# A change to a kernel

A Trainium2 kernel in raw Bass. Each change is traced through the code before it is run; then its result is given, and at the end why.

## The inputs

From the reference program:

~~~python
kernel_name = 'mk_sandwich_d1_jaxref_r2_9a5a61'
~~~

The reference program's inputs, by name, type and shape:

~~~text
L0_attn_x: float32 [2, 4096, 512]
L0_attn_w_qkv: float32 [1536, 512]
L0_attn_w_proj: float32 [512, 512]
L0_attn_b_proj: float32 [512]
L0_ffn_Wq: float32 [512, 512]
L0_ffn_Wk: float32 [512, 512]
L0_ffn_Wv: float32 [512, 512]
L0_ffn_Wqa: float32 [512, 64]
L0_ffn_Wqb: float32 [64, 512]
L0_ffn_Wka: float32 [512, 64]
L0_ffn_Wkb: float32 [64, 512]
L0_ffn_Wg1a: float32 [512, 16]
L0_ffn_Wg1b: float32 [16, 512]
L0_ffn_bg1: float32 [512]
L0_ffn_Wg2a: float32 [512, 16]
L0_ffn_Wg2b: float32 [16, 512]
L0_ffn_bg2: float32 [512]
L0_ffn_We: float32 [512, 4]
L0_ffn_Wga: float32 [512, 64]
L0_ffn_Wgb: float32 [64, 512]
L0_ffn_norm_w: float32 [64]
L0_ffn_Wo: float32 [512, 512]
~~~

## The kernel

This version passes the check below. Parts that the changes do not touch are left out, as marked.

~~~python
import concourse.bass as bass
from concourse import mybir
from contextlib import ExitStack
BATCH, SEQ, C = 2, 4096, 512
P = 128
KT = C // P
TILES = SEQ // P
GT = 4
GROUPS = TILES // GT
H1, D1 = 16, 32
H2, D2 = 8, 64
PAIRS = H2 // 2
# ... lines 13 to 21 left out
W_SCALE = 64.0
QZ_SCALE = 64.0
TINY = 1e-30
LS_SCALE = 16.0
S_SCALE = 8.0
REGION2 = 13056
ACT_SET_LN_EXP = 6
CONSTS = {}
# ... lines 30 to 37 left out
def sandwich_kernel(nc, x_d, wqkv_d, wproj_d, bproj_d, wb_d, wl_d, ws_d, wo_d, nw_d, consts_d, out_d):
    f32, f16 = mybir.dt.float32, mybir.dt.float16
    ALU = mybir.AluOpType
# ... lines 41 to 47 stand in the diff
    q_g = q_d.rearrange("(g t) p c -> g t p c", t=GT)
# ... lines 49 to 55 stand in the diff
        ws = sb("ws", 2, 5, C, dt=f16)
        wo = sb("wo", 2, KT, C, dt=f16)
        nw = sb("nw", 1)
        cst = sb("cst", N_CONSTS)
        zero_eps = sb("zero_eps", 1)
        eps_scaled = sb("eps_scaled", 1)
        ident16 = sb("ident16", P, dt=f16)
        def const(name):
            a, b = CONSTS[name]
            return cst[:, a:b]
# ... lines 66 to 72 stand in the diff
        kden = sb("kden", KT, P)
        region = sb("region", REGION)
        region2 = sb("region2", REGION2)
        cursor = [0, 0]
        def cut(*shape, own=0, dt=f32):
            n = 1
            for k in shape:
                n *= k
            words = n // 2 if dt == f16 else n
            a = (region, region2)[own][:, cursor[own]:cursor[own] + words]
            cursor[own] += words
            if dt == f16:
                a = a.bitcast(f16)
            if len(shape) == 1:
# ... lines 87 to 102 stand in the diff
        xnT, qz16 = cut(2, KT, P, dt=f16), cut(2, KT, P, dt=f16)
        logit_s, lowf = cut(4), cut(2, P)
        low = cut(4, P, dt=f16)
        gch = cut(3 * C)
        logsig = cut(3, C)
# ... lines 108 to 116 left out
        state = cut(PAIRS, PATHS, P, own=1)
        carry = cut(PAIRS, PATHS, D2, own=1)
        sil, x1 = cut(2, C, own=1), cut(2, C, own=1)
        loaded_at = cursor[1]
        xb, qb, ob = cut(2, C, own=1), cut(2, KT, P, own=1), cut(2, C, own=1)
# ... lines 122 to 133 stand in the diff
        osq = qz = og
        same_c, same_d = sb("same_c", P), sb("same_d", P, dt=f16)
        ones16 = sb("ones16", P, dt=f16)
        centred16, halves16 = sb("centred16", P, dt=f16), sb("halves16", 2, dt=f16)
        mb = sb("mb", NEXP, P)
        lab_i = sb("lab_i", P, dt=f16)
        z = sb("z", P)
        st = sb("st", 3, 6)
# ... lines 142 to 149 stand in the diff
        oms, oln, ors = sb("oms", H2), sb("oln", H2), sb("ors", H2)
        psum = ctx.enter_context(nc.psum_tensor("psum", [P, 8, 512], f32))
        bank = [psum[:, i, :] for i in range(8)]
        bank16 = [x.bitcast(f16) for x in bank]
        sems = {}
        def S(name):
            if name not in sems:
# ... lines 157 to 173 stand in the diff
                S(name)
        def cur(n):
            return n + 2
        def prev(n):
            return n + 1
        def loads(n, p):
            return (n - p) * 8 + 16
        def wait_alone(eng, sem, value):
            eng.wait_ge(sem, value)
            eng.nop(nofuse=True)
        def whole(ap):
            return ap.rearrange("p a b -> p (a b)")
        def batches(eng):
            return eng.Fori(0, BATCH)
# ... lines 188 to 195 stand in the diff
                    sp.dma_start(q_g[bass.ds(g, 1), t, :, :].rearrange("a p c -> (a p) c"),
                                 q4[:, t, :, :].rearrange("p a b -> p (a b)")).then_inc(S("q4_out"), 16)
            def load(j, p):
                sp.dma_start(xb[:, p, :], x_p[bass.ds(j, 1), p, :, :].rearrange("a p c -> (a p) c")).then_inc(S(f"xb{p}_in"), 16)
                sp.dma_start(qb[:, p, :, :].rearrange("p a b -> p (a b)"),
                             q_p[bass.ds(j, 1), p, :, :].rearrange("a p c -> (a p) c")).then_inc(S(f"qb{p}_in"), 16)
            def store(j, p):
                wait_alone(sp, S("out_ok"), cur(j * 2 + p))
# ... lines 204 to 222 stand in the diff
                for p in range(2):
                    load(j0, p)
                with sp.Fori(b * (TILES // 2) + 1, b * (TILES // 2) + TILES // 2) as j:
                    for p in range(2):
                        wait_alone(sp, S("x1_ok"), j * 2 + p)
                        wait_alone(sp, S("qz_ok"), j * 2 + p)
                        load(j, p)
                        store(j - 1, p)
            for p in range(2):
                wait_alone(sp, S(f"out{p}"), BATCH * (TILES // 2 * 16) + 1)
        @block.tensor
        def _(pe):
            mm = nc.tensor.matmul
# ... lines 236 to 238 left out
            def mm3(out, lhs, rhs, start, stop):
                mm(out, lhs(0), rhs(0), start=start, stop=False)
                mm(out, lhs(0), rhs(1), start=False, stop=False)
                return mm(out, lhs(1), rhs(0), start=False, stop=stop)
            def den(n, p, back=False):
                pe.wait_ge(S(f"qb{p}_in"), loads(n, p))
                if back:
                    pe.wait_ge(S("on_ok"), prev(n - 1))
# ... lines 247 to 264 left out
            def xn_transpose(n):
                pe.wait_ge(S("xn_ok"), cur(n))
                for g in range(KT):
                    for part in range(2):
                        at = (part * KT + g) * P
# ... lines 270 to 297 left out
            def wide(n, where, w0, done):
                for g in range(KT):
                    last = mm3(bank[where], lambda x: xnT[:, x, g, :], lambda x: wb[:, x, g, w0:w0 + C], g == 0, g == KT - 1)
                last.then_inc(S(done), 1)
# ... lines 302 to 383 left out
            def og_transpose(n, ahead):
# ... lines 385 to 387 left out
                for g in range(KT):
                    for part in range(2):
                        at = (part * KT + g) * P
# ... lines 391 to 397 left out
            def step(n, p, front=True, back=True, ahead=True):
# ... lines 399 to 429 left out
                if ahead:
                    bc(n + 1)
                if back:
                    out_mm(m)
# ... lines 434 to 501 stand in the diff
                den(n0, 0)
                bc(n0, ahead=False)
                pe.wait_ge(S("mix_ok"), b * 2 + 2)
                step(n0, 0, back=False)
                with pe.Fori(b * TILES + 1, b * TILES + TILES - 1, 2) as n:
# ... lines 507 to 511 left out
        def _(act):
            ac = nc.scalar.activation
            act.add_instruction(mybir.InstLoadActFuncSet(name=nc.get_next_instruction_name(), act_func_set_id=ACT_SET_LN_EXP,
                                                         ins=[], outs=[]))
# ... lines 516 to 523 stand in the diff
                ac(lnv[:, k, :], mv[:, k, 1:2], ACT.Ln, bias=eps[:, :]).then_inc(S(f"lnv{k}_ok"), 1)
                act.wait_ge(S(f"lnv{k}_ok"), n + 1)
                ac(rstd[:, k, :], lnv[:, k, :], ACT.Exp, scale=-0.5).then_inc(S(f"rstd{k}"), 1)
            def to_cols(n, dst, where, k, done):
                act.wait_ge(S("tr_pe"), n * 4 + 2 + k)
                ac(dst.rearrange("p a b -> p (a b)"), bank[where], ACT.Copy).then_inc(S(done), 1)
# ... lines 530 to 533 left out
            def front_low(n):
                act.wait_ge(S("t_pe"), cur(n))
                act.wait_ge(S("q1_pe"), prev(n))
                ac(xnT.rearrange("p x a b -> p (x a b)"), bank16[7], ACT.Copy).then_inc(S("xnT_ok"), 1)
                act.wait_ge(S("low_pe"), cur(n))
                act.wait_ge(S("low_ok"), prev(n))
                ac(lowf[:, 0, :], bank[7][:, 0:P], ACT.Identity, bias=one_rows, scale=1.0 / (W_SCALE * S_SCALE))
                ac(lowf[:, 1, :], bank[7][:, P:2 * P], ACT.Copy, scale=1.0 / (W_SCALE * S_SCALE)).then_inc(S("low1_ok"), 1)
                ac(logit_s, bank[7][:, 2 * P:2 * P + NEXP], ACT.Copy, scale=1.0 / W_SCALE).then_inc(S("low0_ok"), 1)
                act.wait_ge(S("ldiff_ok"), n + 1)
                ac(lexp[:, :], ldiff[:, :], ACT.Exp, accum_out=lsum[:, :]).then_inc(S("lexp_ok"), 1)
            def front_gates(n, part):
                if part == 1:
                    act.wait_ge(S("abs_ok"), cur(n))
                    ac(gch, gch, ACT.Exp, scale=-1.0).then_inc(S("ex_ok"), 1)
# ... lines 549 to 554 left out
            def front_sig(n):
                act.wait_ge(S("ls_ok"), cur(n))
                ac(ls16[:, 0].rearrange("p a b -> p (a b)"), logsig[:, 0:2, :].rearrange("p a b -> p (a b)"), ACT.Copy,
                   scale=LS_SCALE).then_inc(S("lsh_ok"), 1)
# ... lines 559 to 575 left out
            def front_exs(n, p):
                act.wait_ge(S("sum_pe"), cur(n))
                act.wait_ge(S("state_ok"), prev(n))
                ac(exs[:, p, :, :, :].rearrange("p a b c -> p (a b c)"), bank[5][:, 0:PAIRS * 10], ACT.Exp,
                   scale=1.0 / LS_SCALE).then_inc(S("exs_ok"), 1)
# ... lines 581 to 604 left out
            def step(n, p, front=True, back=True):
# ... lines 606 to 627 left out
                    front_exps(n)
                    front_exs(n, p)
# ... lines 630 to 678 stand in the diff
                step(n0, 0, back=False)
                with act.Fori(b * TILES + 1, b * TILES + TILES - 1, 2) as n:
                    step(n, 1)
                    step(n + 1, 0)
                step(n0 + TILES - 1, 1)
                step(n0 + TILES, 0, front=False)
                for p in range(2):
                    wait_alone(act, S("out_ok"), cur(n0 + TILES - 2 + p))
# ... lines 687 to 689 left out
        def _(pool):
            for name in CREDITS["gpsimd"]:
                pool.sem_inc(S(name), 1)
            pool.wait_ge(S("setup"), 1)
            pool.nop(nofuse=True)
# ... lines 695 to 721 stand in the diff
                pool.wait_ge(S("state_ok"), cur(n))
                pool.wait_ge(S("inter_pe"), prev(n))
                for e in range(NEXP):
                    last = nc.gpsimd.tensor_tensor(qm[:, e, :, :], q2T, mb[:, e, :].unsqueeze(1).to_broadcast([P, PAIRS, P]), ALU.mult)
                last.then_inc(S("qm_ok"), 1)
            def back_am(n):
                pool.wait_ge(S("am2_ok"), cur(n))
                pool.wait_ge(S("am1_ok"), cur(n))
                nc.gpsimd.tensor_tensor(am1[:, :, :, :], am1[:, :, :, :], am2[:, :, :, :], ALU.add).then_inc(S("am_ok"), 1)
            def front_vm(n):
                pool.wait_ge(S("v_ok"), cur(n))
                pool.wait_ge(S("hm_ok"), cur(n))
                wait_alone(pool, S("u_pe"), prev(n))
                for e in range(NEXP):
                    last = nc.gpsimd.tensor_scalar(vm[:, e, :], v, m4[:, e:e + 1], 1.0, ALU.mult, ALU.mult)
                last.then_inc(S("vm_ok"), 1)
            def front_k2(n):
                pool.wait_ge(S("kfac_ok"), n + 1)
                nc.gpsimd.tensor_tensor(kd.rearrange("p (h d) -> p h d", h=H2), kd.rearrange("p (h d) -> p h d", h=H2),
                                        kfac[:, :].unsqueeze(2).to_broadcast([P, H2, D2]), ALU.mult).then_inc(S("kr_ok"), 1)
                pool.wait_ge(S("e2_ok"), cur(n))
                pool.wait_ge(S("kr_ok"), cur(n))
                nc.gpsimd.tensor_tensor(k2g, kd, em2, ALU.mult).then_inc(S("k2g_ok"), 1)
            def front_state(n):
                pool.wait_ge(S("decay_ok"), n + 1)
                pool.wait_ge(S("inter_pe"), prev(n))
                pool.wait_ge(S("carry_ok"), prev(n))
                pool.wait_ge(S("vm_ok"), cur(n))
                for odd, done in ((0, "state_half"), (1, "state_ok")):
# ... lines 751 to 753 left out
                    nc.gpsimd.tensor_tensor(state[h, :, :, h], carry[h, :, :, :],
                                            decay[h, :, :].unsqueeze(3).to_broadcast([D2, PAIRS, PATHS, D2]),
                                            ALU.mult).then_inc(S(done), 1)
            def step(n, p, front=True, back=True):
                if back:
                    back_qm(n - 1)
                    back_am(n - 1)
                if front:
# ... lines 762 to 771 stand in the diff
                    step(n, 1)
                    step(n + 1, 0)
                step(n0 + TILES - 1, 1)
                step(n0 + TILES, 0, front=False)
        @block.vector
        def _(dve):
# ... lines 778 to 780 left out
            ve.memset(zero_eps[:, :], EPS)
            ve.memset(eps_scaled[:, :], EPS * W_SCALE * W_SCALE)
            ve.memset(z[:, :], 0.0)
            ve.memset(exs[:, :, :, :, :], 1.0)
            ve.memset(mv[:, :, :], 1.0)
# ... lines 786 to 797 stand in the diff
            def heads(ap):
                return ap.rearrange("p (h d) -> p h d", h=H2)
            def wide(ap, n):
                return ap.unsqueeze(2).to_broadcast([ap.shape[0], ap.shape[1], n])
            def stats(n, k, src):
                ve.bn_stats(st[:, k, :], src).then_inc(S(f"st{k}_ok"), 1)
                wait_alone(dve, S(f"st{k}_ok"), n + 1)
                ve.bn_aggr(mv[:, k, :], st[:, k, :]).then_inc(S(f"mv{k}_ok"), 1)
            def normed(n, k, dst, src, done, value):
                dve.wait_ge(S(f"rstd{k}"), n + 1)
                ve.tensor_scalar(dst, src, mv[:, k, 0:1], rstd[:, k, :], ALU.subtract, ALU.mult).then_inc(S(done), 1)
                dve.wait_ge(S(done), value)
            def split(n, dst, src, high, done):
                ve.tensor_copy(dst[:, 0], src).then_inc(S(high), 1)
                dve.wait_ge(S(high), n + 1)
                ve.tensor_tensor(dst[:, 1], src, dst[:, 0], ALU.subtract).then_inc(S(done), 1)
            def front_y(n):
                dve.wait_ge(S("y_pe"), cur(n))
                ve.scalar_tensor_tensor(y, bank[6], 1.0 / (QZ_SCALE * W_SCALE), bproj[:, :], ALU.mult, ALU.add).then_inc(S("y_ok"), 1)
            def front_y_stats(n):
                dve.wait_ge(S("y_ok"), cur(n))
                stats(n, 0, y)
                dve.wait_ge(S("mv0_ok"), n + 1)
                ve.tensor_scalar(y, y, mv[:, 0, 0:1], None, ALU.subtract).then_inc(S("yc_ok"), 1)
            def front_residual(n, p):
                dve.wait_ge(S("yc_ok"), n + 1)
                dve.wait_ge(S("rstd0"), n + 1)
                dve.wait_ge(S(f"xb{p}_in"), loads(n, p))
# ... lines 826 to 832 stand in the diff
                dve.wait_ge(S("rstd1"), n + 1)
                dve.wait_ge(S("t_pe"), prev(n))
                ve.tensor_scalar(xn[:, 0], xc, rstd[:, 1, :], None, ALU.mult).then_inc(S("xnh_ok"), 1)
                dve.wait_ge(S("xnh_ok"), n + 1)
                ve.scalar_tensor_tensor(xn[:, 1], xc, rstd[:, 1, :], xn[:, 0], ALU.mult, ALU.subtract).then_inc(S("xn_ok"), 1)
            def back_masks(n):
                dve.wait_ge(S("a_pe"), n * 2 + 2)
                dve.wait_ge(S("o_pe"), prev(n))
# ... lines 841 to 843 left out
                last.then_inc(S("am1_ok"), 1)
            def back_masks2(n):
                dve.wait_ge(S("a_pe"), n * 2 + 3)
                dve.wait_ge(S("am_ok"), prev(n))
# ... lines 848 to 850 left out
                last.then_inc(S("am2_ok"), 1)
            def back_carry(n):
                dve.wait_ge(S("u_pe"), cur(n))
                dve.wait_ge(S("state_ok"), cur(n))
# ... lines 855 to 872 left out
                ve.tensor_tensor(low[up, 3, :], lowf[down, 1, :], low[down, 3, :], ALU.subtract).then_inc(S("low_ok"), 1)
# ... lines 874 to 884 left out
                ve.tensor_scalar(lab_i[:, :], ident, lab[:, :], None, ALU.mult).then_inc(S("labi_ok"), 1)
# ... lines 886 to 976 left out
                ve.tensor_tensor(ob[:, p, :], ob[:, p, :], x1[:, p, :], ALU.add).then_inc(S("out_ok"), 1)
            def step(n, p, front=True, back=True, ahead=True):
# ... lines 979 to 1018 left out
                    front_gated_q2(n)
                if back:
# ... lines 1021 to 1068 stand in the diff
                dve.wait_ge(S("carry_zero"), b + 1)
                dve.wait_ge(S("mix_f_ok"), b + 1)
                ve.tensor_scalar(flat(mix[:, 0]), flat(mix_f), W_SCALE, None, ALU.mult).then_inc(S("mix_ok"), 1)
                n0 = b * TILES
                ahead_z(n0)
                dve.wait_ge(S("mix_ok"), b * 2 + 1)
                ve.scalar_tensor_tensor(flat(mix[:, 1]), flat(mix_f), W_SCALE, flat(mix[:, 0]), ALU.mult, ALU.subtract).then_inc(S("mix_ok"), 1)
# ... lines 1076 to 1083 left out
def layouts(i):
# ... lines 1085 to 1096 left out
    for gate, (w, bias) in enumerate((("L0_ffn_Wg1b", "L0_ffn_bg1"), ("L0_ffn_Wg2b", "L0_ffn_bg2"))):
# ... lines 1098 to 1104 left out
    def put(name, value):
        lo, hi = CONSTS[name]
# ... lines 1107 to 1120 left out
    return {
        "x": np.ascontiguousarray(a["L0_attn_x"].reshape(BATCH * SEQ, C)),
        "wqkv": tiles(a["L0_attn_w_qkv"].T),
        "wproj": tiles(a["L0_attn_w_proj"].T),
        "bproj": np.ascontiguousarray(np.broadcast_to(a["L0_attn_b_proj"][None], (P, C))),
        "wb": tiles(np.concatenate([a["L0_ffn_Wq"], a["L0_ffn_Wk"], a["L0_ffn_Wv"]], 1)),
        "wl": tiles(low),
        "ws": second,
        "wo": tiles(a["L0_ffn_Wo"]),
        "nw": np.ascontiguousarray(np.tile(a["L0_ffn_norm_w"], 2)[:, None]),
# ... lines 1131 to 1143 left out
~~~

## The check

Each version is built for the chip and then run in the instruction-level simulator with its race detector on. The run must end, and the outputs must be finite and agree with the reference within bounds. A version can fail by a data race, a semaphore race, a deadlock, NaN or inf, wrong values, a read of memory that it has not written, or a refusal by the build. The simulator fills memory that was never written with NaN and refuses most reads of bytes that still belong to an earlier tile.

## Change 1, to the kernel above

~~~diff
--- before.py
+++ after.py
@@ -41,7 +41,7 @@
     ACT = mybir.ActivationFunctionType
     X = mybir.AxisListType.X
     q_d = nc.dram_tensor("q_cols", [BATCH * TILES, P, KT * P], f32, kind="Internal").ap()
-    x_g = x_d.rearrange("(g t p) c -> g p t c", p=P, t=GT)
+    x_t = x_d.rearrange("(n p) c -> n p c", p=P)
     x_p = x_d.rearrange("(j a p) c -> j a p c", p=P, a=2)
     out_p = out_d.rearrange("(j a p) c -> j a p c", p=P, a=2)
     q_p = q_d.rearrange("(j a) p c -> j a p c", a=2)
@@ -49,7 +49,7 @@
     with ExitStack() as ctx:
         def sb(name, *shape, dt=f32):
             return ctx.enter_context(nc.sbuf_tensor(name, [P, *shape], dt))
-        wqkv = sb("wqkv", 2, KT, 3 * C, dt=f16)
+        wqk = sb("wqk", 2, KT, 2 * C, dt=f16)
         bproj = sb("bproj", C)
         wb = sb("wb", 2, KT, 3 * C, dt=f16)
         wl = sb("wl", 2, KT, L_COLS, dt=f16)
@@ -66,7 +66,6 @@
         ident, causal, centred, halves = const("ident"), const("causal"), const("centred"), const("halves")
         blocks, score, one_rows = const("blocks"), const("score"), const("one_rows")
         sel_den = const("sel_den").rearrange("p (g m) -> p g m", g=KT)
-        CTXW = P + 1
         mix = sb("mix", 2, KT, C, dt=f16)
         sel_k = sb("sel_k", KT, P)
         rk = sb("rk", KT)
@@ -87,16 +86,19 @@
                 return a
             names = "abcd"[:len(shape)]
             return a.rearrange(f"p ({' '.join(names)}) -> p {' '.join(names)}", **dict(zip(names, shape)))
-        xn4 = cut(2, GT, C, dt=f16)
+        xn8 = cut(2 * GT, 2 * C, dt=f16)
         xT4 = cut(2, 2, KT, GT * P, dt=f16)
         q4 = cut(GT, KT, P)
-        kk, vv = cut(C), cut(KT, CTXW)
-        xf4 = cut(GT, C)
-        mix_f = xf4
-        ctx_sum, ctx_blk = cut(KT, CTXW), cut(KT, P)
+        xf = cut(C)
+        k16 = cut(2, C, dt=f16)
         assert cursor[0] <= REGION, cursor
-        cursor[0] = GT * C
-        w_in = cut(KT, 3 * C)
+        cursor[0] = 0
+        moment = cut(KT, C)
+        ctxT = cut(KT, P)
+        cursor[0] = 2 * GT * C
+        w_in = cut(KT, 2 * C)
+        cursor[0] = 2 * GT * C
+        mix_f = cut(KT, C)
         cursor[0] = 0
         y, xn = cut(C), cut(2, C, dt=f16)
         xc = y
@@ -122,12 +124,15 @@
         assert cursor[1] <= REGION2, cursor
         cursor[1] = loaded_at
         x4 = cut(GT, C, own=1)
+        kacc = cut(2, C, own=1)
+        assert cursor[1] <= REGION2, cursor
         cursor[1] = 0
         wb_in, wl_in, ws_in = cut(KT * 3 * C, own=1), cut(KT * L_COLS, own=1), cut(5 * C, own=1)
         assert cursor[1] <= loaded_at, cursor
         wo_in = mix.rearrange("p x a b -> p (x a b)").bitcast(f32)
         cursor[1] = 0
-        wproj = cut(KT, C, own=1)
+        wproj, wv = cut(KT, C, own=1), cut(KT, C, own=1)
+        ksum_c = sb("ksum_c", KT)
         decay = sb("decay", PAIRS, PATHS)
         exs = sb("exs", 2, PAIRS, PATHS, 2)
         og, og16, ogT = sb("og", C), sb("og16", 2, C, dt=f16), sb("ogT", 2, KT, P, dt=f16)
@@ -142,8 +147,9 @@
         mv = sb("mv", 3, 2)
         lnv = sb("lnv", 3, 1)
         rstd = sb("rstd", 3, 1)
-        lnv1, rstd1 = sb("lnv1", GT, 1), sb("rstd1", GT, 1)
-        st1, mv1 = sb("st1", GT, 6), sb("mv1", GT, 2)
+        lnv1, rstd1 = sb("lnv1", 1), sb("rstd1", 1)
+        st1, mv1 = sb("st1", 6), sb("mv1", 2)
+        ones = sb("ones", 1)
         lmax, ldiff, lexp, lsum, rr, rq = sb("lmax", 1), sb("ldiff", 4), sb("lexp", 4), sb("lsum", 1), sb("rr", 1), sb("rq", 1)
         lscore, lab, m4, hm = sb("lscore", 4), sb("lab", 1), sb("m4", 4), sb("hm", NEXP, 2, dt=f16)
         kmax, ksum, krec, kfac = sb("kmax", H2), sb("ksum", H2), sb("krec", H2), sb("kfac", H2)
@@ -157,17 +163,17 @@
                 sems[name] = ctx.enter_context(nc.semaphore(name))
             return sems[name]
         CREDITS = {
-            "scalar": ["xT4_full", "kv0_full", "kv1_full", "q_read",
+            "scalar": ["xT4_full", "kh_ok", "q_read",
                        "xnT_ok", "low1_ok", "low0_ok", "lexp_ok", "abs_ok", "ex_ok", "ln_ok", "sig_ok",
                        "v_ok", "ke_ok", "e1_ok", "e2_ok", "exs_ok", "q1T_ok", "k1T_ok", "q2T_ok", "k2T_ok",
                        "osq_ok", "ogT_ok"],
-            "vector": ["xn4_ok", "xf4_ok", "low_ok", "ctx_ok", "y_ok", "x1_ok", "xn_ok", "am1_ok", "am2_ok", "carry_ok", "labi_ok",
+            "vector": ["xn8_ok", "xf_ok", "kl_ok", "low_ok", "y_ok", "x1_ok", "xn_ok", "am1_ok", "am2_ok", "carry_ok", "labi_ok",
                        "same_ok", "mb_ok", "ls_ok", "lsl_ok", "sil_ok", "kd_ok", "k1g_ok", "q1g_ok", "q2g_ok",
                        "z_ok", "qz_ok", "on_ok", "og_ok", "obn_ok", "out_ok", "hm_ok"],
-            "tensor": ["xT4_pe", "q_pe", "kv_done", "ctx_tile_pe", "y_pe", "tr_pe", "a_pe", "t_pe", "u_pe", "low_pe",
+            "tensor": ["xT4_pe", "q_pe", "k_pe", "moment_pe", "y_pe", "tr_pe", "a_pe", "t_pe", "u_pe", "low_pe",
                        "inter_pe", "rx_pe", "g_pe", "o_pe", "k1_pe", "k2_pe", "q1_pe", "cum1_pe", "cum_pe", "sum_pe",
                        "den_pe", "og_pe", "bc_pe", "wo_pe", "v_pe"],
-            "gpsimd": ["qm_ok", "am_ok", "vm_ok", "kr_ok", "k2g_ok", "state_ok"],
+            "gpsimd": ["kacc_ok", "qm_ok", "am_ok", "vm_ok", "kr_ok", "k2g_ok", "state_ok"],
         }
         for names in CREDITS.values():
             for name in names:
@@ -188,8 +194,8 @@
         block = ctx.enter_context(nc.Block())
         @block.sync
         def _(sp):
-            def load_group(g):
-                sp.dma_start(x4, x_g[bass.ds(g, 1), :, :, :].rearrange("a p t c -> (a p) t c")).then_inc(S("x4_in"), 16)
+            def load_tile(u, slot):
+                sp.dma_start(x4[:, slot, :], x_t[bass.ds(u, 1), :, :].rearrange("a p c -> (a p) c")).then_inc(S(f"x4{slot}_in"), 16)
             def store_q(g):
                 wait_alone(sp, S("q_read"), g * KT + KT + 1)
                 for t in range(GT):
@@ -204,19 +210,26 @@
                 sp.dma_start(out_p[bass.ds(j, 1), p, :, :].rearrange("a p c -> (a p) c"), ob[:, p, :]).then_inc(S(f"out{p}"), 16)
             sp.dma_start(cst[:, :], consts_d).then_inc(S("consts_in"), 16)
             for k in range(KT):
-                sp.dma_start(w_in[:, k, :], wqkv_d[:, k, :]).then_inc(S(f"wqkv{k}_in"), 16)
+                sp.dma_start(w_in[:, k, :], wqkv_d[:, k, 0:2 * C]).then_inc(S(f"wqk{k}_in"), 16)
             for name in ("q4_out", "out0", "out1"):
                 sp.sem_inc(S(name), 1)
             with batches(sp) as b:
                 g0 = b * GROUPS
                 wait_alone(sp, S("x1_ok"), b * TILES + 1)
                 wait_alone(sp, S("qz_ok"), b * TILES + 1)
-                load_group(g0)
-                with sp.Fori(b * GROUPS, b * GROUPS + GROUPS - 1) as g:
-                    wait_alone(sp, S("xf4_ok"), cur(g))
-                    load_group(g + 1)
+                for t in range(GT):
+                    load_tile(g0 * GT + t, t)
+                wait_alone(sp, S("xf_ok"), cur(g0 * GT))
+                load_tile((g0 + 1) * GT, 0)
+                with sp.Fori(b * GROUPS, b * GROUPS + GROUPS - 2) as g:
+                    for t in range(1, GT + 1):
+                        wait_alone(sp, S("xf_ok"), cur(g * GT + t))
+                        load_tile(g * GT + t + GT, t % GT)
                     store_q(g)
-                wait_alone(sp, S("xf4_ok"), cur(g0 + GROUPS - 1))
+                for t in range(1, GT):
+                    wait_alone(sp, S("xf_ok"), cur((g0 + GROUPS - 2) * GT + t))
+                    load_tile((g0 + GROUPS - 1) * GT + t, t)
+                store_q(g0 + GROUPS - 2)
                 store_q(g0 + GROUPS - 1)
                 wait_alone(sp, S("q4_out"), (b + 1) * (16 * GT * GROUPS) + 1)
                 j0 = b * (TILES // 2)
@@ -434,68 +447,74 @@
                 if front:
                     half_sums(n)
             with batches(pe) as b:
-                def transpose4(g, t):
-                    if t == 0:
-                        pe.wait_ge(S("xn4_ok"), cur(g))
+                def transpose4(g, p, t):
+                    u = g * GT + t
+                    pe.wait_ge(S("xn8_ok"), cur(u))
                     pe.wait_ge(S("xT4_full"), g * GT + max(t, 1))
                     for k in range(KT):
                         for part in range(2):
                             at = (part * KT + k) * P
-                            last = nc.tensor.transpose(bank16[t % 2][:, at:at + P], xn4[:, part, t, k * P:(k + 1) * P], ident16[:, :])
+                            last = nc.tensor.transpose(bank16[t % 2][:, at:at + P],
+                                                       xn8[:, p * GT + t, part * C + k * P:part * C + (k + 1) * P], ident16[:, :])
                     last.then_inc(S("xT4_pe"), 1)
-                def context(g, t):
-                    pe.wait_ge(S("kv0_full"), g * GT + t + 2)
-                    pe.wait_ge(S("kv1_full"), g * GT + t + 2)
-                    if t == 0:
-                        pe.wait_ge(S("ctx_ok"), prev(g))
-                    for h in range(KT):
-                        last = mm(bank[6 + h // 2][:, (h % 2) * CTXW:(h % 2 + 1) * CTXW], kk[:, h * P:(h + 1) * P], vv[:, h, :],
-                                  start=(t == 0 and h % 2 == 0), stop=(t == GT - 1), skip_group_check=True)
-                    last.then_inc(S("ctx_tile_pe"), 1)
+                def keys(g, p, t):
+                    u = g * GT + t
+                    pe.wait_ge(S("xT4_full"), cur(u))
+                    pe.wait_ge(S("kl_ok"), prev(u))
+                    for k in range(KT):
+                        last = mm3(bank[2], lambda x: xT4[:, p, x, k, t * P:(t + 1) * P], lambda x: wqk[:, x, k, C:2 * C],
+                                   k == 0, k == KT - 1)
+                    last.then_inc(S("k_pe"), 1)
+                def queries(g, p, m):
+                    if m == 0:
+                        pe.wait_ge(S("xT4_full"), g * GT + GT + 1)
+                    pe.wait_ge(S("q_read"), g * KT + m + 1)
+                    for k in range(KT):
+                        last = mm3(bank[3], lambda x: wqk[:, x, k, m * P:(m + 1) * P], lambda x: xT4[:, p, x, k, :],
+                                   k == 0, k == KT - 1)
+                    last.then_inc(S("q_pe"), 1)
+                def moments(g, p, t, first, final):
+                    pe.wait_ge(S("kl_ok"), cur(g * GT + t))
+                    for j in range(KT):
+                        for x, y_, begins, ends in ((0, 0, True, False), (0, 1, False, False), (1, 0, False, True)):
+                            last = mm(bank[4 + j], xn8[:, p * GT + t, x * C + j * P:x * C + (j + 1) * P], k16[:, y_, :],
+                                      start=first and begins, stop=final and ends, skip_group_check=True)
+                    last.then_inc(S("moment_pe"), 1)
                 def group(g, p, first=False, ahead=True):
-                    pe.wait_ge(S("xT4_full"), g * GT + GT + 1)
-                    pe.wait_ge(S("q_read"), g * KT + 1)
-                    for m in range(KT):
-                        if m >= 2:
-                            pe.wait_ge(S("q_read"), g * KT + m)
-                        for k in range(KT):
-                            last = mm3(bank[2 + m % 2], lambda x: wqkv[:, x, k, m * P:(m + 1) * P], lambda x: xT4[:, p, x, k, :],
-                                       k == 0, k == KT - 1)
-                        last.then_inc(S("q_pe"), 1)
-                        if m == 0 and not first:
-                            context(g - 1, GT - 1)
                     for t in range(GT):
-                        for side in range(2):
-                            pe.wait_ge(S(f"kv{side}_full"), g * GT + t + 1)
-                            for k in range(KT):
-                                last = mm3(bank[4 + side], lambda x: xT4[:, p, x, k, t * P:(t + 1) * P],
-                                           lambda x: wqkv[:, x, k, C * (1 + side):C * (2 + side)], k == 0, k == KT - 1)
-                            last.then_inc(S("kv_done"), 1)
-                            if side == 0:
-                                if t > 0:
-                                    context(g, t - 1)
-                                if ahead:
-                                    transpose4(g + 1, t)
+                        keys(g, p, t)
+                        if ahead:
+                            transpose4(g + 1, 1 - p, t)
+                        queries(g, p, t)
+                        moments(g, p, t, first and t == 0, not ahead and t == GT - 1)
                 g0 = b * GROUPS
                 for t in range(GT):
-                    transpose4(g0, t)
+                    transpose4(g0, 0, t)
                 group(g0, 0, first=True)
                 with pe.Fori(b * GROUPS + 1, b * GROUPS + GROUPS - 1, 2) as g:
                     group(g, 1)
                     group(g + 1, 0)
                 group(g0 + GROUPS - 1, 1, ahead=False)
-                context(g0 + GROUPS - 1, GT - 1)
-                pe.wait_ge(S("ctx_blk_ok"), b + 1)
+                pe.wait_ge(S("kacc_ok"), cur(b * TILES + TILES - 1))
                 for g in range(KT):
-                    last = nc.tensor.transpose(bank[0][:, g * P:(g + 1) * P], ctx_blk[:, g, :], ident)
-                last.then_inc(S("ctx_blk_pe"), 1)
+                    for x in range(2):
+                        last = mm(bank[1][:, g:g + 1], kacc[:, x, g * P:(g + 1) * P], ones[:, :], start=(x == 0), stop=(x == 1))
+                last.then_inc(S("ctx_pe"), 1)
+                pe.wait_ge(S("moment_ok"), b * 2 + 2)
+                pe.wait_ge(S("wv_in"), b * 16 + 16)
+                for g in range(KT):
+                    for j in range(KT):
+                        last = mm(bank[0][:, g * P:(g + 1) * P], wv[:, j, g * P:(g + 1) * P], moment[:, j, g * P:(g + 1) * P],
+                                  start=(j == 0), stop=(j == KT - 1))
+                last.then_inc(S("ctx_pe"), 1)
+                pe.wait_ge(S("ctx_ok"), b * 5 + 2)
                 for g in range(KT):
                     last = nc.tensor.transpose(bank[5][:, g * P:(g + 1) * P], kden[:, g, :], ident)
-                last.then_inc(S("kden_pe"), 1)
-                pe.wait_ge(S("ctxT_ok"), b + 1)
+                last.then_inc(S("ctx_pe"), 1)
+                pe.wait_ge(S("ctx_ok"), b * 5 + 5)
                 pe.wait_ge(S("wproj_in"), b * 16 + 16)
                 for g in range(KT):
-                    mm(bank[1 + g], ctx_sum[:, g, 0:P], wproj[:, g, :], start=True, stop=True).then_inc(S("mix_pe"), 1)
+                    mm(bank[(1, 2, 3, 4)[g]], ctxT[:, g, :], wproj[:, g, :], start=True, stop=True).then_inc(S("mix_pe"), 1)
                 pe.wait_ge(S("mix_f_ok"), b + 1)
                 pe.wait_ge(S("sel_k_ok"), b + 1)
                 n0 = b * TILES
@@ -516,8 +535,8 @@
             for name in CREDITS["scalar"]:
                 act.sem_inc(S(name), 1)
             for k in range(KT):
-                act.wait_ge(S(f"wqkv{k}_in"), 16)
-                ac(wqkv[:, 0, k, :], w_in[:, k, :], ACT.Copy, scale=W_SCALE).then_inc(S("wqkv_high"), 1)
+                act.wait_ge(S(f"wqk{k}_in"), 16)
+                ac(wqk[:, 0, k, :], w_in[:, k, :], ACT.Copy, scale=W_SCALE).then_inc(S("wqk_high"), 1)
             act.wait_ge(S("setup"), 1)
             def rstd_of(n, k, done_stat, eps=zero_eps):
                 act.wait_ge(S(done_stat), n + 1)
@@ -630,49 +649,54 @@
                 if back:
                     back_norm3(m)
             with batches(act) as b:
-                def norm4(g):
-                    act.wait_ge(S("mv1_all"), g + 1)
-                    ac(lnv1[:, :, :], mv1[:, :, 1:2], ACT.Ln, bias=zero_eps[:, :]).then_inc(S("lnv_all"), 1)
-                    act.wait_ge(S("lnv_all"), g + 1)
-                    ac(rstd1[:, :, :], lnv1[:, :, :], ACT.Exp, scale=-0.5).then_inc(S("rstd1_all"), 1)
+                def norm_tile(u):
+                    act.wait_ge(S("xmv_ok"), u + 1)
+                    ac(lnv1[:, :], mv1[:, 1:2], ACT.Ln, bias=zero_eps[:, :]).then_inc(S("xlnv_ok"), 1)
+                    act.wait_ge(S("xlnv_ok"), u + 1)
+                    ac(rstd1[:, :], lnv1[:, :], ACT.Exp, scale=-0.5).then_inc(S("xrstd_ok"), 1)
                 def full4(g, p, t):
-                    act.wait_ge(S("xT4_pe"), g * GT + t + 2)
+                    act.wait_ge(S("xT4_pe"), cur(g * GT + t))
                     ac(xT4[:, p, :, :, t * P:(t + 1) * P].rearrange("p x k c -> p (x k) c"),
                        bank16[t % 2].rearrange("p (k c) -> p k c", k=2 * KT), ACT.Copy).then_inc(S("xT4_full"), 1)
-                def group(g, p, ahead=True):
-                    act.wait_ge(S("q4_out"), g * (16 * GT) + 1)
-                    for m in range(KT):
-                        act.wait_ge(S("q_pe"), g * KT + m + 2)
-                        ac(q4[:, :, m, :], bank[2 + m % 2].rearrange("p (t c) -> p t c", t=GT), ACT.Relu,
-                           scale=1.0 / W_SCALE).then_inc(S("q_read"), 1)
-                        if ahead and m == 0:
-                            norm4(g + 1)
+                def key_high(u):
+                    act.wait_ge(S("k_pe"), cur(u))
+                    act.wait_ge(S("moment_pe"), prev(u))
+                    act.wait_ge(S("kacc_ok"), prev(u))
+                    ac(k16[:, 0, :], bank[2], ACT.Relu).then_inc(S("kh_ok"), 1)
+                def query(g, m):
+                    if m == 0:
+                        act.wait_ge(S("q4_out"), g * (16 * GT) + 1)
+                    act.wait_ge(S("q_pe"), g * KT + m + 2)
+                    ac(q4[:, :, m, :], bank[3].rearrange("p (t c) -> p t c", t=GT), ACT.Relu,
+                       scale=1.0 / W_SCALE).then_inc(S("q_read"), 1)
+                def group(g, p, ahead=True, more=True):
                     for t in range(GT):
-                        act.wait_ge(S("kv_done"), 2 * (g * GT + t) + 2)
-                        act.wait_ge(S("ctx_tile_pe"), g * GT + t + 1)
-                        ac(kk, bank[4], ACT.Relu, scale=1.0 / W_SCALE).then_inc(S("kv0_full"), 1)
+                        if more if t == GT - 1 else ahead:
+                            norm_tile(g * GT + t + GT + 1)
+                        key_high(g * GT + t)
                         if ahead:
                             full4(g + 1, 1 - p, t)
-                        act.wait_ge(S("kv_done"), 2 * (g * GT + t) + 3)
-                        ac(vv[:, :, 0:P], bank[5].rearrange("p (k c) -> p k c", k=KT), ACT.Copy,
-                           scale=1.0 / W_SCALE).then_inc(S("kv1_full"), 1)
+                        query(g, t)
                 g0 = b * GROUPS
-                norm4(g0)
-                for t in range(GT):
-                    full4(g0, 0, t)
+                for t in range(GT + 1):
+                    norm_tile(g0 * GT + t)
+                    if t < GT:
+                        full4(g0, 0, t)
                 with act.Fori(b * GROUPS, b * GROUPS + GROUPS - 2, 2) as g:
                     group(g, 0)
                     group(g + 1, 1)
-                group(g0 + GROUPS - 2, 0)
-                group(g0 + GROUPS - 1, 1, ahead=False)
-                act.wait_ge(S("ctx_blk_pe"), b + 1)
-                ac(ctx_sum[:, :, 0:P], bank[0].rearrange("p (k c) -> p k c", k=KT), ACT.Copy).then_inc(S("ctxT_ok"), 1)
-                act.wait_ge(S("kden_pe"), b + 1)
+                group(g0 + GROUPS - 2, 0, more=False)
+                group(g0 + GROUPS - 1, 1, ahead=False, more=False)
+                act.wait_ge(S("moment_pe"), cur(b * TILES + TILES - 1))
+                for j in range(2):
+                    last = ac(moment[:, j, :], bank[4 + j], ACT.Copy)
+                last.then_inc(S("moment_ok"), 1)
+                act.wait_ge(S("ctx_pe"), b * 3 + 3)
                 ac(sel_k[:, :, :].rearrange("p a b -> p (a b)"), bank[5], ACT.Copy, scale=QZ_SCALE).then_inc(S("sel_k_ok"), 1)
                 for g in range(KT):
                     act.wait_ge(S("mix_pe"), b * KT + g + 1)
                     if g == 0:
-                        act.wait_ge(S("rk_ok"), b * 2 + 2)
+                        act.wait_ge(S("ctx_ok"), b * 5 + 4)
                     last = ac(mix_f[:, g, :], bank[1 + g], ACT.Copy, scale=rk[:, g:g + 1])
                 last.then_inc(S("mix_f_ok"), 1)
                 n0 = b * TILES
@@ -695,27 +719,40 @@
             for dst, src in ((bproj[:, :], bproj_d), (nw[:, :], nw_d), (wb_in, whole(wb_d)),
                              (wl_in, whole(wl_d)), (ws_in, whole(ws_d)), (wo_in, whole(wo_d))):
                 pool.dma_start(dst, src).then_inc(S("weights_in"), 16)
-            pool.wait_ge(S("weights_in"), 16 * 6)
-            late = ((wb_in, wb, W_SCALE, 1.0), (wl_in, wl, W_SCALE, 1.0), (ws_in, ws, S_SCALE, 1.0), (wo_in, wo, W_SCALE, nw[:, :]))
-            for src, dst, scale, by in late:
-                last = nc.gpsimd.tensor_scalar(src, src, by, scale, ALU.mult, ALU.mult)
-            last.then_inc(S("late_steps"), 1)
-            pool.wait_ge(S("late_steps"), 1)
-            for src, dst, scale, by in late:
-                last = nc.gpsimd.tensor_scalar(dst[:, 0, :, :].rearrange("p a b -> p (a b)"), src, 1.0, 1.0, ALU.mult, ALU.mult)
-            last.then_inc(S("late_steps"), 1)
-            pool.wait_ge(S("late_steps"), 2)
-            for src, dst, scale, by in late:
-                last = nc.gpsimd.tensor_tensor(dst[:, 1, :, :].rearrange("p a b -> p (a b)"), src,
-                                               dst[:, 0, :, :].rearrange("p a b -> p (a b)"), ALU.subtract)
-            last.then_inc(S("late_steps"), 1)
-            pool.wait_ge(S("late_steps"), 3)
-            gate_rows = ws_in[:, 0:2 * C]
-            nc.gpsimd.tensor_scalar(gate_rows, whole(ws[:, 1, 0:2, :]), const("take_low"), 1.0, ALU.mult, ALU.mult)
-            nc.gpsimd.tensor_scalar(whole(ws[:, 0, 0:2, :]), whole(ws[:, 0, 0:2, :]), const("take_high"), 1.0,
-                                    ALU.mult, ALU.mult).then_inc(S("late_steps"), 1)
-            pool.wait_ge(S("late_steps"), 4)
-            nc.gpsimd.tensor_tensor(whole(ws[:, 0, 0:2, :]), whole(ws[:, 0, 0:2, :]), gate_rows, ALU.add).then_inc(S("late_split"), 1)
+            def late(src, dst, scale, by, n, lo, hi):
+                flat_to = dst.rearrange("p x a b -> p x (a b)")
+                nc.gpsimd.tensor_scalar(src[:, lo:hi], src[:, lo:hi], by, scale, ALU.mult, ALU.mult).then_inc(S("late_steps"), 1)
+                pool.wait_ge(S("late_steps"), 3 * n + 1)
+                nc.gpsimd.tensor_scalar(flat_to[:, 0, lo:hi], src[:, lo:hi], 1.0, 1.0, ALU.mult, ALU.mult).then_inc(S("late_steps"), 1)
+                pool.wait_ge(S("late_steps"), 3 * n + 2)
+                nc.gpsimd.tensor_tensor(flat_to[:, 1, lo:hi], src[:, lo:hi], flat_to[:, 0, lo:hi], ALU.subtract).then_inc(S("late_steps"), 1)
+            def late_piece(n):
+                if n == 0:
+                    pool.wait_ge(S("weights_in"), 16 * 6)
+                if n < 6:
+                    late(wb_in, wb, W_SCALE, 1.0, n, n * 1024, n * 1024 + 1024)
+                elif n < 8:
+                    late(wl_in, wl, W_SCALE, 1.0, n, (n - 6) * 520, (n - 6) * 520 + 520)
+                elif n < 10:
+                    late(ws_in, ws, S_SCALE, 1.0, n, (n - 8) * 1280, (n - 8) * 1280 + 1280)
+                else:
+                    late(wo_in, wo, W_SCALE, nw[:, :], n, (n - 10) * 1024, (n - 10) * 1024 + 1024)
+            def late_gates():
+                pool.wait_ge(S("late_steps"), 36)
+                gate_rows = ws_in[:, 0:2 * C]
+                nc.gpsimd.tensor_scalar(gate_rows, whole(ws[:, 1, 0:2, :]), const("take_low"), 1.0, ALU.mult, ALU.mult)
+                nc.gpsimd.tensor_scalar(whole(ws[:, 0, 0:2, :]), whole(ws[:, 0, 0:2, :]), const("take_high"), 1.0,
+                                        ALU.mult, ALU.mult).then_inc(S("late_steps"), 1)
+                pool.wait_ge(S("late_steps"), 37)
+                nc.gpsimd.tensor_tensor(whole(ws[:, 0, 0:2, :]), whole(ws[:, 0, 0:2, :]), gate_rows, ALU.add).then_inc(S("late_split"), 1)
+                pool.wait_ge(S("late_split"), 1)
+            def load_context_weights():
+                pool.dma_start(wv, wqkv_d[:, :, 2 * C:3 * C]).then_inc(S("wv_in"), 16)
+                pool.dma_start(wproj, wproj_d).then_inc(S("wproj_in"), 16)
+            def add_keys(u):
+                pool.wait_ge(S("kl_ok"), cur(u))
+                pool.wait_ge(S("kacc_ok"), prev(u))
+                nc.gpsimd.tensor_tensor(kacc, kacc, k16, ALU.add).then_inc(S("kacc_ok"), 1)
             def back_qm(n):
                 pool.wait_ge(S("q2T_ok"), cur(n))
                 pool.wait_ge(S("mb_ok"), cur(n))
@@ -762,10 +799,25 @@
                     front_vm(n)
                     front_k2(n)
                     front_state(n)
-            pool.wait_ge(S("late_split"), 1)
-            with batches(pool) as b:
-                wait_alone(pool, S("out_ok"), b * TILES + 1)
-                pool.dma_start(wproj, wproj_d).then_inc(S("wproj_in"), 16)
+            for b in range(BATCH):
+                if b > 0:
+                    wait_alone(pool, S("out_ok"), b * TILES + 1)
+                    for p in range(2):
+                        wait_alone(pool, S(f"out{p}"), b * (TILES // 2 * 16) + 1)
+                nc.gpsimd.memset(kacc, 0.0).then_inc(S("kacc_zero"), 1)
+                pool.wait_ge(S("kacc_zero"), b + 1)
+                if b == 0:
+                    for u in range(TILES):
+                        add_keys(u)
+                        if 4 <= u < 16:
+                            late_piece(u - 4)
+                        elif u == 16:
+                            late_gates()
+                            load_context_weights()
+                else:
+                    load_context_weights()
+                    with pool.Fori(b * TILES, b * TILES + TILES) as u:
+                        add_keys(u)
                 n0 = b * TILES
                 step(n0, 0, back=False)
                 with pool.Fori(b * TILES + 1, b * TILES + TILES - 1, 2) as n:
@@ -786,12 +838,13 @@
             dve.wait_ge(S("consts_in"), 16)
             ve.tensor_copy(ident16[:, :], ident)
             ve.memset(ones16[:, :], 1.0)
+            ve.memset(ones[:, :], 1.0)
             ve.tensor_copy(centred16[:, :], centred)
             ve.tensor_copy(halves16[:, :], halves)
             for k in range(KT):
-                dve.wait_ge(S(f"wqkv{k}_in"), 16)
-                dve.wait_ge(S("wqkv_high"), k + 1)
-                last = ve.scalar_tensor_tensor(wqkv[:, 1, k, :], w_in[:, k, :], W_SCALE, wqkv[:, 0, k, :], ALU.mult, ALU.subtract)
+                dve.wait_ge(S(f"wqk{k}_in"), 16)
+                dve.wait_ge(S("wqk_high"), k + 1)
+                last = ve.scalar_tensor_tensor(wqk[:, 1, k, :], w_in[:, k, :], W_SCALE, wqk[:, 0, k, :], ALU.mult, ALU.subtract)
             last.then_inc(S("setup"), 1)
             def flat(ap):
                 return ap.rearrange("p a b -> p (a b)")
@@ -826,7 +879,7 @@
                 ve.scalar_tensor_tensor(x1[:, p, :], y, rstd[:, 0, :], xb[:, p, :], ALU.mult, ALU.add).then_inc(S("x1_ok"), 1)
                 dve.wait_ge(S("x1_ok"), cur(n))
                 stats(n, 1, x1[:, p, :])
-                dve.wait_ge(S("mv1_ok"), n + 1)
+                dve.wait_ge(S("xmv_ok"), n + 1)
                 ve.tensor_scalar(xc, x1[:, p, :], mv[:, 1, 0:1], None, ALU.subtract).then_inc(S("xc_ok"), 1)
             def front_normed(n):
                 dve.wait_ge(S("xc_ok"), n + 1)
@@ -1021,48 +1074,60 @@
                     back_out(m, mp)
             with batches(dve) as b:
                 dve.wait_ge(S("out_ok"), b * TILES + 1)
-                ve.memset(vv[:, :, P:CTXW], 1.0)
-                ve.memset(ctx_sum[:, :, :], 0.0).then_inc(S("ctx_zero"), 1)
-                dve.wait_ge(S("ctx_zero"), b + 1)
-                def norm4(g):
-                    dve.wait_ge(S("x4_in"), g * 16 + 16)
+                def tile_stats(g, t):
+                    u = g * GT + t
+                    dve.wait_ge(S(f"x4{t}_in"), g * 16 + 16)
+                    ve.bn_stats(st1[:, :], x4[:, t, :]).then_inc(S("xst_ok"), 1)
+                    wait_alone(dve, S("xst_ok"), u + 1)
+                    ve.bn_aggr(mv1[:, :], st1[:, :]).then_inc(S("xmv_ok"), 1)
+                def tile_normed(g, p, t, moments_before=None):
+                    u = g * GT + t
+                    dve.wait_ge(S("xrstd_ok"), u + 1)
+                    ve.tensor_scalar(xf, x4[:, t, :], mv1[:, 0:1], rstd1[:, :], ALU.subtract, ALU.mult).then_inc(S("xf_ok"), 1)
+                    dve.wait_ge(S("xf_ok"), cur(u))
+                    if moments_before is not None:
+                        dve.wait_ge(S("moment_pe"), prev(moments_before))
+                    ve.tensor_copy(xn8[:, p * GT + t, 0:C], xf).then_inc(S("xh_ok"), 1)
+                    dve.wait_ge(S("xh_ok"), u + 1)
+                    ve.tensor_tensor(xn8[:, p * GT + t, C:2 * C], xf, xn8[:, p * GT + t, 0:C], ALU.subtract).then_inc(S("xn8_ok"), 1)
+                def key_low(u):
+                    dve.wait_ge(S("kh_ok"), cur(u))
+                    ve.scalar_tensor_tensor(k16[:, 1, :], bank[2], 0.0, k16[:, 0, :], ALU.max, ALU.subtract).then_inc(S("kl_ok"), 1)
+                def group(g, p, ahead=True, more=True):
                     for t in range(GT):
-                        last = ve.bn_stats(st1[:, t, :], x4[:, t, :])
-                    last.then_inc(S("st1_all"), 1)
-                    wait_alone(dve, S("st1_all"), g + 1)
-                    for t in range(GT):
-                        last = ve.bn_aggr(mv1[:, t, :], st1[:, t, :])
-                    last.then_inc(S("mv1_all"), 1)
-                    dve.wait_ge(S("rstd1_all"), g + 1)
-                    for t in range(GT):
-                        last = ve.tensor_scalar(xf4[:, t, :], x4[:, t, :], mv1[:, t, 0:1], rstd1[:, t, :], ALU.subtract, ALU.mult)
-                    last.then_inc(S("xf4_ok"), 1)
-                    dve.wait_ge(S("xf4_ok"), cur(g))
-                    dve.wait_ge(S("xT4_pe"), g * GT + 1)
-                    ve.tensor_copy(flat(xn4[:, 0]), flat(xf4)).then_inc(S("xh4_ok"), 1)
-                    dve.wait_ge(S("xh4_ok"), g + 1)
-                    ve.tensor_tensor(flat(xn4[:, 1]), flat(xf4), flat(xn4[:, 0]), ALU.subtract).then_inc(S("xn4_ok"), 1)
-                def add_context(g):
-                    dve.wait_ge(S("ctx_tile_pe"), g * GT + GT + 1)
-                    for k in range(2):
-                        last = ve.tensor_tensor(ctx_sum[:, 2 * k:2 * k + 2, :],
-                                                bank[6 + k][:, 0:2 * CTXW].rearrange("p (a b) -> p a b", a=2),
-                                                ctx_sum[:, 2 * k:2 * k + 2, :], ALU.add)
-                    last.then_inc(S("ctx_ok"), 1)
+                        now = g * GT + t
+                        next_g, next_p, next_t = (g + 1, 1 - p, t + 1) if t < GT - 1 else (g + 2, p, 0)
+                        go = more if t == GT - 1 else ahead
+                        if go:
+                            tile_stats(next_g, next_t)
+                        key_low(now)
+                        if go:
+                            tile_normed(next_g, next_p, next_t, now)
                 g0 = b * GROUPS
-                norm4(g0)
-                with dve.Fori(b * GROUPS, b * GROUPS + GROUPS - 1) as g:
-                    norm4(g + 1)
-                    add_context(g)
-                    dve.wait_ge(S("ctx_ok"), cur(g))
-                add_context(g0 + GROUPS - 1)
-                dve.wait_ge(S("ctx_ok"), cur(g0 + GROUPS - 1))
-                ve.tensor_tensor(kden[:, :, :], sel_den, ctx_sum[:, :, P:CTXW].to_broadcast([P, KT, P]), ALU.mult)
-                ve.tensor_tensor(ctx_blk[:, :, :], ctx_sum[:, :, 0:P], blocks.unsqueeze(1).to_broadcast([P, KT, P]), ALU.mult)\
-                    .then_inc(S("ctx_blk_ok"), 1)
-                ve.tensor_scalar(rk[:, :], ctx_sum[:, :, P], TINY, None, ALU.max).then_inc(S("rk_ok"), 1)
-                dve.wait_ge(S("rk_ok"), b * 2 + 1)
-                ve.reciprocal(rk[:, :], rk[:, :]).then_inc(S("rk_ok"), 1)
+                for t in range(GT):
+                    tile_stats(g0, t)
+                    tile_normed(g0, 0, t)
+                tile_stats(g0 + 1, 0)
+                tile_normed(g0 + 1, 1, 0)
+                with dve.Fori(b * GROUPS, b * GROUPS + GROUPS - 2, 2) as g:
+                    group(g, 0)
+                    group(g + 1, 1)
+                group(g0 + GROUPS - 2, 0, more=False)
+                group(g0 + GROUPS - 1, 1, ahead=False, more=False)
+                dve.wait_ge(S("moment_pe"), cur(b * TILES + TILES - 1))
+                for j in range(2, KT):
+                    last = ve.tensor_copy(moment[:, j, :], bank[4 + j])
+                last.then_inc(S("moment_ok"), 1)
+                dve.wait_ge(S("ctx_pe"), b * 3 + 1)
+                ve.tensor_scalar(ksum_c[:, :], bank[1][:, 0:KT], 1.0 / W_SCALE, None, ALU.mult).then_inc(S("ctx_ok"), 1)
+                dve.wait_ge(S("ctx_ok"), b * 5 + 1)
+                ve.tensor_tensor(kden[:, :, :], sel_den, wide(ksum_c[:, :], P), ALU.mult).then_inc(S("ctx_ok"), 1)
+                ve.tensor_scalar(rk[:, :], ksum_c[:, :], TINY, None, ALU.max).then_inc(S("ctx_ok"), 1)
+                dve.wait_ge(S("ctx_ok"), b * 5 + 3)
+                ve.reciprocal(rk[:, :], rk[:, :]).then_inc(S("ctx_ok"), 1)
+                dve.wait_ge(S("ctx_pe"), b * 3 + 2)
+                ve.scalar_tensor_tensor(ctxT, bank[0].rearrange("p (g m) -> p g m", g=KT), 1.0 / W_SCALE,
+                                        blocks.unsqueeze(1).to_broadcast([P, KT, P]), ALU.mult, ALU.mult).then_inc(S("ctx_ok"), 1)
                 dve.wait_ge(S("late_split"), 1)
                 ve.memset(state, 0.0)
                 ve.memset(carry, 0.0).then_inc(S("carry_zero"), 1)
~~~

### Trace

1. Hunks in order.
   - `x_g` becomes `x_t`. `wqkv` becomes `wqk`, without V. `CTXW` goes.
   - Region cuts: `xn8`, `xT4`, `q4`, `xf`, `k16`, with `moment`, `ctxT`, `w_in`, `mix_f` overlaid. Region2: `kacc` after `x4`, and `wv` beside `wproj`.
   - `lnv1`, `rstd1`, `st1`, `mv1` shrink to one tile. `ones` and `ksum_c` are new. Credits are renamed.
   - SP loads x per tile and slot (`x40_in`..`x43_in`) and stores q per group.
   - PE: `keys` bank 2, `queries` bank 3, `moments` banks 4-7, transposes banks 0-1, then context algebra on `ctx_pe`/`ctx_ok`.
   - ACT: `norm_tile`, `key_high`, `query`, two `moment` copies.
   - Pool: late weight work in 12 pieces, `add_keys`, `load_context_weights`.
   - DVE: `ones` memset and `wqk` split; in `front_residual` the wait before `xc` goes from `mv1_ok` to `xmv_ok`; then `tile_stats`, `tile_normed`, `key_low` and the context tail.

2. Space and overlays. `xn8` is 8*1024/2 = 4096 words, `xT4` 4096, `q4` 2048, `xf` 512, `k16` 512: 11264 in all. `REGION` is not printed, so that total cannot be compared. `w_in` takes words 4096..8191, under `xT4`. ACT passes `act.wait_ge(S("setup"), 1)` before any `full4`, and `setup` follows the last read of `w_in`. `moment` (0..2047) and `ctxT` (2048..2559) lie on `xn8`; both are written after `moment_pe` reaches its last value. `mix_f` lies on `xT4`, whose readers precede the last moments in TensorE order. In region2, `x4` + `kacc` is 3072 words, the size of `xb` + `qb` + `ob`.

3. SP loads. For batch 0, tiles 0-3 fill slots 0-3, then tile 4 goes to slot 0 after `xf_ok` >= 2. Loop g=0: t=1 waits `xf_ok` >= 3, loads tile 5 to slot 1; t=4 waits 6, loads tile 8 to slot 0. At g=5, t=4 loads tile 28. The tail loads 29-31. Each slot gets eight loads, so `g * 16 + 16` holds, and batch 1 begins at 8*16+16. One load is outstanding per slot semaphore.

4. Could `store_q(g)` block SP while others need a load? It waits on the queries of g, which follow transposes of tiles (g+1, 0..3) and DVE's `tile_stats(g+2, 0)`. All were loaded earlier in that same iteration, tile (g+2,0) at t=4. After the loop, tiles (g0+7,1..3) need `xf_ok` for (g0+6,1..3), which DVE produces in group g0+5. No cycle.

5. DVE front pipeline. `tile_stats` for u+5 overwrites `mv1`. Its previous readers are ACT's Ln, covered by the `xrstd_ok` wait, and the `xf` op, covered by `xf_ok`. `tile_normed` waits `moment_pe` >= prev(now) = now+1, so moments through now-1 are complete; its slot last held now-3. The transposes of that tile come earlier in the TensorE queue. The slot is free.

6. Bank 2: `keys(u)` waits `kl_ok` >= u+1, so tile u-1 was read by both ACT and DVE, and DVE reads only after `kh_ok`, so no collision. Bank 3: `queries` waits `q_read` >= gKT+m+1, all earlier ones read. Banks 0/1: tile t=2 waits `xT4_full` >= 4g+2, which means tile 4g has been evacuated. `k16` rewriting waits `moment_pe` and `kacc_ok` at prev(u). These hold.

7. Banks 4-7: only the first matmul of each batch starts a bank, one group per bank, so no bits are cleared mid-sum. The context tail: `moment_ok` reaches 2b+2 only when both ACT's and DVE's copies finish, then `ctx_pe` 3b+1, 3b+2, 3b+3 follow in TensorE order. `ctx_ok`: 1 `ksum_c`, 2 `kden`, 3 max, 4 reciprocal, 5 `ctxT`. PE's waits of 2 and 5 and ACT's 4 match. Bank 5 is retaken after ACT's copy, bank 1 after `ksum_c` was read.

8. Pool. `kacc` is zeroed before `add_keys(0)`. `late_steps` advance by three per piece, 12 pieces give 36, then gates; `wv`/`wproj` overwrite `wb_in` only after `late_split`. Batch 1 first waits on `out_ok` and both output stores, because `kacc` lies on `ob`. `add_keys(32)` waits `kl_ok` >= 34. Count checks out.

9. The changed wait in `front_residual`. After `stats(n, 1, x1[:, p, :])`, whose last instruction is `ve.bn_aggr(mv[:, k, :], st[:, k, :]).then_inc(S(f"mv{k}_ok"), 1)`, comes `dve.wait_ge(S("xmv_ok"), n + 1)` and then `ve.tensor_scalar(xc, x1[:, p, :], mv[:, 1, 0:1], ...)`. Which instruction increments `xmv_ok`? Only `tile_stats`: `ve.bn_aggr(mv1[:, :], st1[:, :])`, into the different buffer `mv1`.

10. Values: DVE issues all 32 `tile_stats` of batch 0 before any `step`. At n=0, `xmv_ok` is 32 and the threshold is 1; at n=31, 32 against 32. In batch 1 it is 64 against 33..64. The wait is met already and holds nothing back. It cannot hang, and it does not order `bn_aggr` before the read.

11. Does another line close it? Inside `stats`, `wait_alone(dve, S(f"st{k}_ok"), n + 1)` orders `bn_stats` before `bn_aggr`, not `bn_aggr` before its consumer. The `x1_ok` wait precedes `stats`. The later `rstd1` wait in `front_normed` follows the read. The parallel path keeps its own wait: `front_y_stats` has `dve.wait_ge(S("mv0_ok"), n + 1)` before reading `mv[:, 0, 0:1]`. Program order is not enough: the Trainium skill states that a [P,1] statistic used as the next VectorE op's per-partition scalar, with no semaphore between, is read stale.

12. Weighing. The prologue and context phase show no earlier failure in the printed lines. From n=0, `bn_aggr` writes `mv[:, 1, :]` and the next DVE compute instruction reads it unordered, on every tile and every schedule. A stale mean could also shift the values, but the race detector should report the pair first. The forecast is a data race on `mv` in `front_residual`.

Verdict before the run: it fails with a data race (chance of passing: 4 in 100).

### Result

The version failed with a data race.

~~~text
RaceCondition: Single-core race (core 0)
READ(mv) without proper synchronization with prior op WRITE(mv) which is DVE instruction #229, but this READ is only synchronized with DVE instructions through #228.
Prior Instruction I-4179 : DVE BNStatsAggregate out=[dt.float32@mv_set+2:[[6, 128], [1, 2]]] in=[dt.float32@st_set+6:[[18, 128], [1, 6]]]  update:S[mv1_ok]++1
Current Instruction I-4181 : DVE TensorScalarPtr wait:S[xmv_ok]>=R[DVE_tmp_3750] out=[dt.float32@region_set:[[12804, 128], [1, 512]]] in=[dt.float32@region2_set+8960:[[13056, 128], [1, 512]], dt.float32@mv_set+2:[[6, 128], [1, 1]]] op0=AluOpType.subtract reverse0=False op1=AluOpType.bypass reverse1=False apply_transpose=False is_tensor_scalar_addr=False is_scalar_tensor_tensor=False is_tensor_tensor_scan=False negate_second_output=False  update:S[xc_ok]++1
~~~

## Trying a fix

Steps 9 to 12 found this fault. The message's write is step 9's `bn_aggr` into `mv`, instruction #229, which raises `mv1_ok`; its read is the `xc` op, which waits on `xmv_ok` and is synchronized only through #228. The repair tried here waits on `mv1_ok` at `n + 1`; no other printed wait has this slip.

~~~diff
--- before.py
+++ after.py
@@ -880,5 +880,5 @@
                 dve.wait_ge(S("x1_ok"), cur(n))
                 stats(n, 1, x1[:, p, :])
-                dve.wait_ge(S("xmv_ok"), n + 1)
+                dve.wait_ge(S("mv1_ok"), n + 1)
                 ve.tensor_scalar(xc, x1[:, p, :], mv[:, 1, 0:1], None, ALU.subtract).then_inc(S("xc_ok"), 1)
             def front_normed(n):
~~~

`stats(n, 1, ...)` raises `mv1_ok` once per tile, and the semaphore carries no credit, so `n + 1` is reached exactly when this tile's `bn_aggr` is complete. The wait follows its own increment on the same engine, so it cannot deadlock. No space or other count changes. The remaining risk is a second fault in the new context phase or the later steps, which the first one hid; the counts recomputed in the trace make that unlikely. Chance of passing: 93 in 100.

The patched version passed the check.

The run confirms the one-line patch for this check; the patched version was not run on a chip. The patch cures the fault: the wait now counts the writer's own increment. It gives up no part of the change's new context phase and only puts one wait back. The printed lines show no other place to mend.

## Why change 1 failed

The deciding rule is on the VectorE page of the Trainium skill: program order does not make a same-engine read-after-write safe. It reports, as measured on trn2, a [P,1] statistic from `tensor_reduce`, used as the next op's scalar with no semaphore between, stale in every trial. A chip would thus likely be harmed too, though `bn_aggr` itself was not run. Before the change, the wait for `mv1_ok` at `n + 1` protected these lines.

The trace in hindsight. Steps 9 to 11 decided it, and they hold. Two side details are false, and neither touches the forecast. Step 4 says all those tiles were loaded in the same iteration, but tile (g+1, 0) was loaded before it, at t=4 of the iteration before or ahead of the loop, so the tile is still there in time. Step 7 puts `ctx_pe` 3b+1 after `moment_ok`, but the `kacc` matmuls that raise it stand before TensorE's wait on `moment_ok`; only 3b+2 and 3b+3 follow that wait. Step 2 left the region total open because `REGION` was not printed; the message shows a row of 12804 words for `region_set`, so 11264 fits. Step 9's claim about the only incrementer rests on printed lines, with parts of the vector block left out; the message and the patched run agree with it. The patched version, which differs in this one wait, agrees with the closings of steps 3 to 8 in the simulator only. The stale mean of step 12 was not run.

To carry over. When a change renames or adds semaphores, check at each edited wait that the increment it counts comes from the access that must finish first, or from an instruction ordered after that access, even when both are on VectorE. A wait that older increments already meet does not order a read after a newer write.
